# Filler matmuls between tensor-engine phases around chunks 2 and 3, and the normalisation of chunk 3 moved from the scalar engine to the vector engine

A Trainium2 kernel in raw Bass, reviewed for correctness before it was run.

## The reference

~~~python
import numpy as np
import jax
import jax.numpy as jnp
def _softmax(x, axis=-1):
    return jax.nn.softmax(x, axis=axis)
def _gelu(x):
    return jax.nn.gelu(x, approximate=True)
def _silu(x):
    return jax.nn.silu(x)
def _sigmoid(x):
    return jax.nn.sigmoid(x)
def _layernorm(x, axis=-1, eps=1e-05):
    m = jnp.mean(x, axis=axis, keepdims=True)
    v = jnp.var(x, axis=axis, keepdims=True)
    return (x - m) / jnp.sqrt(v + eps)
def _scatter_add(tgt, idx, src, axis=0):
    return tgt.at[idx].add(src)
def _segment_sum(src, seg, n):
    return jax.ops.segment_sum(src, seg, n)
kernel_name = 'mk_adaln_d1_jaxref_r2_c5599c'
def setup_inputs(seed: int=0):
    np.random.seed(seed)
    _w = jnp.asarray
    def _L0_attn_setup():
        import jax, jax.numpy as jnp
        import numpy as np
        DT = 0.01
        OMEGA_MAX = 100.0
        key = jax.random.key(seed)
        ks = jax.random.split(key, 7)
        B, T, D, M = (4, 2048, 512, 64)
        N = 2 * M
        u = jax.random.normal(ks[0], (B, T, D), dtype=jnp.float32)
        W_omega = jax.random.normal(ks[1], (M, D), dtype=jnp.float32) * 0.02
        b_omega = jnp.ones((M,), dtype=jnp.float32)
        W_zeta = jax.random.normal(ks[2], (M, D), dtype=jnp.float32) * 0.02
        b_zeta = jnp.zeros((M,), dtype=jnp.float32)
        W_B = jax.random.normal(ks[3], (N, D), dtype=jnp.float32) * (0.1 / np.sqrt(D))
        b_B = jnp.zeros((N,), dtype=jnp.float32)
        C = jax.random.normal(ks[4], (D, N), dtype=jnp.float32) * 0.01
        D_mat = jax.random.normal(ks[5], (D, D), dtype=jnp.float32) * 0.01
        return dict(u=u, W_omega=W_omega, b_omega=b_omega, W_zeta=W_zeta, b_zeta=b_zeta, W_B=W_B, b_B=b_B, C=C, D_mat=D_mat)
    _L0_attn_in = _L0_attn_setup()
    def _L0_ffn_setup():
        import jax, jax.numpy as jnp
        import numpy as np
        DIM = 512
        def _reference_tuple_inner(x, W_r, W_k, W_v, mu_r, mu_k):
            B, T, C = x.shape
            x_prev = jnp.concatenate([jnp.zeros((B, 1, C), x.dtype), x[:, :-1, :]], axis=1)
            xr = mu_r * x + (1.0 - mu_r) * x_prev
            xk = mu_k * x + (1.0 - mu_k) * x_prev
            r = jax.nn.sigmoid(jnp.einsum('btc,dc->btd', xr, W_r))
            k = jnp.einsum('btc,dc->btd', xk, W_k)
            k_act = jnp.square(jax.nn.relu(k))
            out = r * jnp.einsum('btc,dc->btd', k_act, W_v)
            new_state = x[:, -1, :]
            return (out, new_state)
        key = jax.random.key(seed)
        ks = jax.random.split(key, 6)
        B, T, C = (8, 1024, DIM)
        x = jax.random.normal(ks[0], (B, T, C), dtype=jnp.float32)
        s = 1.0 / np.sqrt(C)
        W_r = jax.random.uniform(ks[1], (C, C), jnp.float32, -s, s)
        W_k = jax.random.uniform(ks[2], (C, C), jnp.float32, -s, s)
        W_v = jax.random.uniform(ks[3], (C, C), jnp.float32, -s, s)
        mu_r = jax.random.uniform(ks[4], (C,), jnp.float32)
        mu_k = jax.random.uniform(ks[5], (C,), jnp.float32)
        return {'x': x, 'W_r': W_r, 'W_k': W_k, 'W_v': W_v, 'mu_r': mu_r, 'mu_k': mu_k}
    _L0_ffn_in = _L0_ffn_setup()
    _L0_c = _w((lambda *s: np.random.randn(*s).astype(np.float32) * 0.05)(4, 512))
    _L0_wmod = _w((lambda *s: np.random.randn(*s).astype(np.float32) * 0.05)(512, 6 * 512) * 512 ** (-0.5))
    _d = {'L0_attn_u': _L0_attn_in['u'], 'L0_attn_W_omega': _L0_attn_in['W_omega'], 'L0_attn_b_omega': _L0_attn_in['b_omega'], 'L0_attn_W_zeta': _L0_attn_in['W_zeta'], 'L0_attn_b_zeta': _L0_attn_in['b_zeta'], 'L0_attn_W_B': _L0_attn_in['W_B'], 'L0_attn_b_B': _L0_attn_in['b_B'], 'L0_attn_C': _L0_attn_in['C'], 'L0_attn_D_mat': _L0_attn_in['D_mat'], 'L0_ffn_W_r': _L0_ffn_in['W_r'], 'L0_ffn_W_k': _L0_ffn_in['W_k'], 'L0_ffn_W_v': _L0_ffn_in['W_v'], 'L0_ffn_mu_r': _L0_ffn_in['mu_r'], 'L0_ffn_mu_k': _L0_ffn_in['mu_k'], 'L0_c': _L0_c, 'L0_wmod': _L0_wmod}
    _x0 = _d['L0_attn_u']
    _d['L0_attn_u'] = jax.random.normal(jax.random.fold_in(jax.random.key(seed), 1), (4, 2048, 512), dtype=_x0.dtype)
    del _x0
    return _d
def reference(L0_attn_u, L0_attn_W_omega, L0_attn_b_omega, L0_attn_W_zeta, L0_attn_b_zeta, L0_attn_W_B, L0_attn_b_B, L0_attn_C, L0_attn_D_mat, L0_ffn_W_r, L0_ffn_W_k, L0_ffn_W_v, L0_ffn_mu_r, L0_ffn_mu_k, L0_c, L0_wmod):
    def _L0_attn_ref(u, W_omega, b_omega, W_zeta, b_zeta, W_B, b_B, C, D_mat):
        import jax, jax.numpy as jnp
        import numpy as np
        DT = 0.01
        OMEGA_MAX = 100.0
        B, T, D = u.shape
        M = W_omega.shape[0]
        omega = jax.nn.softplus(jnp.einsum('btd,md->btm', u, W_omega) + b_omega)
        omega = jnp.clip(omega, 0.0001, OMEGA_MAX)
        zeta = jax.nn.sigmoid(jnp.einsum('btd,md->btm', u, W_zeta) + b_zeta)
        A = omega * omega
        S = 1.0 / (1.0 + DT * DT * A)
        d = 1.0 - zeta
        F = jnp.einsum('btd,nd->btn', u, W_B) + b_B
        def step(x, inp):
            A_t, S_t, d_t, F_t = inp
            z = x[:, :M]
            y = x[:, M:]
            z_new = d_t * (S_t * z - DT * A_t * S_t * y)
            y_new = d_t * (DT * S_t * z + S_t * y)
            x_new = jnp.concatenate([z_new, y_new], axis=-1) + F_t
            return (x_new, x_new)
        x0 = jnp.zeros((B, 2 * M), dtype=u.dtype)
        tm = lambda a: jnp.swapaxes(a, 0, 1)
        _, xs = jax.lax.scan(step, x0, (tm(A), tm(S), tm(d), tm(F)))
        xs = jnp.swapaxes(xs, 0, 1)
        y = jnp.einsum('btn,dn->btd', xs, C) + jnp.einsum('bte,de->btd', u, D_mat)
        return y
    def _L0_ffn_ref(x, W_r, W_k, W_v, mu_r, mu_k):
        import jax, jax.numpy as jnp
        import numpy as np
        DIM = 512
        def _reference_tuple_inner(x, W_r, W_k, W_v, mu_r, mu_k):
            B, T, C = x.shape
            x_prev = jnp.concatenate([jnp.zeros((B, 1, C), x.dtype), x[:, :-1, :]], axis=1)
            xr = mu_r * x + (1.0 - mu_r) * x_prev
            xk = mu_k * x + (1.0 - mu_k) * x_prev
            r = jax.nn.sigmoid(jnp.einsum('btc,dc->btd', xr, W_r))
            k = jnp.einsum('btc,dc->btd', xk, W_k)
            k_act = jnp.square(jax.nn.relu(k))
            out = r * jnp.einsum('btc,dc->btd', k_act, W_v)
            new_state = x[:, -1, :]
            return (out, new_state)
        return _reference_tuple_inner(x, W_r, W_k, W_v, mu_r, mu_k)[0]
    x = L0_attn_u
    mod = (_silu(L0_c) @ L0_wmod).reshape(L0_c.shape[0], 6, 1, -1)
    sa, ca, ga, sb, cb, gb = (mod[:, 0], mod[:, 1], mod[:, 2], mod[:, 3], mod[:, 4], mod[:, 5])
    ga = (2 * (ga >= 0) - 1) * jnp.maximum(jnp.abs(ga), 0.25)
    gb = (2 * (gb >= 0) - 1) * jnp.maximum(jnp.abs(gb), 0.25)
    h = _layernorm(x, axis=-1) * (1 + ca) + sa
    x = x + ga * _L0_attn_ref(h, L0_attn_W_omega, L0_attn_b_omega, L0_attn_W_zeta, L0_attn_b_zeta, L0_attn_W_B, L0_attn_b_B, L0_attn_C, L0_attn_D_mat)
    h = _layernorm(x, axis=-1) * (1 + cb) + sb
    x = x + gb * _L0_ffn_ref(h, L0_ffn_W_r, L0_ffn_W_k, L0_ffn_W_v, L0_ffn_mu_r, L0_ffn_mu_k)
    return x
_drawn_inputs = setup_inputs
def setup_inputs(seed=0):
    import zlib
    import numpy as np
    out = dict(_drawn_inputs(seed))
    spreads = {'L0_attn_b_omega': (1.0, 0.6), 'L0_attn_b_zeta': (0.0, 0.8), 'L0_attn_b_B': (0.0, 0.8)}
    factors = {'L0_attn_W_omega': 8.0,
     'L0_attn_W_zeta': 8.0,
     'L0_attn_W_B': 8.0,
     'L0_attn_C': 8.0,
     'L0_ffn_W_r': 8.0,
     'L0_ffn_W_k': 3.042,
     'L0_ffn_W_v': 2.768,
     'L0_ffn_mu_r': 8.0,
     'L0_ffn_mu_k': 5.032}
    for name, (base, spread) in spreads.items():
        noise = np.random.default_rng([zlib.crc32(name.encode()), seed]).standard_normal(out[name].shape)
        drawn = base * np.exp(spread * noise) if base else spread * noise
        out[name] = jnp.asarray(drawn.astype(out[name].dtype))
    for name, factor in factors.items():
        out[name] = (out[name] * factor).astype(out[name].dtype)
    return out
~~~

## The kernel before

This version passed the check below.

Parts that the change does not touch are left out, as marked.

~~~python
from contextlib import ExitStack
import numpy as np
import concourse.bass as bass
from concourse import mybir
F32 = mybir.dt.float32
F32R = mybir.dt.float32r
ALU = mybir.AluOpType
ACT = mybir.ActivationFunctionType
B, T, D, M = 4, 2048, 512, 64
P = 128
KC = D // P
CHUNK, UNIT, HALF = 512, 256, 256
CPB = T // CHUNK
UPB = T // UNIT
NCHUNK, NUNIT = B * CPB, B * UPB
TPU, TPC = UNIT // P, CHUNK // P
TOP = 4
DT, OMEGA_MIN, OMEGA_MAX, EPS, GATE_MIN = 0.01, 1e-4, 100.0, 1e-5, 0.25
EXP_CAP = 1e30
A_K, A_R, B_K, B_R, FIRST_K, FIRST_R, SHIFT, NTAB = 0, 4, 8, 12, 16, 20, 24, 28
STEP_ZETA, STEP_OMEGA, STEP_RECIPROCAL = 1, 3, 5
STEP_PREFIX = STEP_RECIPROCAL + 11 + 4 * (TOP - 1) + 5 * ((HALF >> TOP).bit_length() - 1)
STEP_ROOTS = STEP_PREFIX + 6
STEPS = STEP_ROOTS + 2 * (TOP - 1) + 5
EDGES = 2 + 3 * (UPB - 1)
ACT_LN1 = (1, 2, 3, 4)
LAST = ((0, slice(0, D)), (1, slice(0, D // 2)), (1, slice(D // 2, D)))
WARM = (20, 8)
def build(nc, d):
    ctx = ExitStack()
    with ctx:
        def sb(name, shape, dt=F32):
            return ctx.enter_context(nc.sbuf_tensor(name, shape, dt))
        def sem(name):
            return ctx.enter_context(nc.semaphore(name))
# ... lines 36 to 80 left out
        with nc.sbuf_tensor("stage_mix", [P, 2, KC, D], F32) as stage_mix:
            pass
        mixs = [[sb(f"mix_{n}_{w}", [P, KC, UNIT], F32R) for w in ("hi", "lo")] for n in "kr"]
        with nc.sbuf_tensor("stage_kk", [P, KC, D], F32) as stage_kk:
            pass
        kks = [sb(f"kk_{m}", [P, KC, UNIT], F32R) for m in ("hi", "lo")]
        with nc.sbuf_tensor("stage_out", [P, KC, D], F32) as stage_out:
# ... lines 88 to 106 left out
        STAGE = {"sa": x2_a, "ca": x2_b, "proj": kk[:, :, :].rearrange("p a (c t) -> p (a c) t", c=2),
                 "wd": stage_out, "wc": xs, "ga": x2_a, "gb": mix_place, "cb": stage_mix[:, 1], "sb": mix_place,
                 "wk": stage_mix[:, 0], "wr": x2_b, "wv": stage_kk}
        def banks(name):
            return ctx.enter_context(nc.psum_tensor(name, [P, 2, 512], F32))
# ... lines 112 to 188 left out
        ROW = {"sa": f0_rows[:, 0, :], "ca": f0_rows[:, 1, :], "cb": f0_rows[:, 1, :], "sb": rt[0:B, 0, :]}
        MOD_PART = {"sa": 0, "ca": 1, "ga": 2, "sb": 3, "cb": 4, "gb": 5}
        WEIGHTS = {"proj": proj, "wd": wd, "wc": wc, "wk": wk, "wr": wr, "wv": wv}
        def h_done(q, k):
            return q * KC + k + 1 - (2 if q else 0)
        block = ctx.enter_context(nc.Block())
        @block.sync
        def _(sp):
            def x0_half(i):
                sp.dma_start(x_in[:, 2 * i:2 * i + 2, :], x_rows[0][:, 2 * i:2 * i + 2, :]).then_inc(s_x0[i], 16)
            def mod_in(what):
                sp.dma_start(STAGE[what][:, :, :], mod_piece(MOD_PART[what])).then_inc(s_in[what], 16)
# ... lines 201 to 216 left out
            sp.wait_ge(s_t1, KC)
            sp.dma_start(x_in[:, :, :], x_rows[1]).then_inc(s_xin, 16)
            mod_in("cb")
            sp.wait_ge(s_mod["gb"], 1)
# ... lines 221 to 240 left out
            sp.wait_ge(s_t1, 2 * KC)
            sp.dma_start(x_in[:, :, :], x_rows[2]).then_inc(s_xin, 16)
            sp.wait_ge(s_weight_hi["wr"], 1)
            sp.wait_ge(s_weight_lo["wr"], 1)
            sp.dma_start(x2[:, 2], x_units[2]).then_inc(s_x2in[2], 16)
            sp.wait_ge(s_t1, 3 * KC)
            sp.dma_start(x_in[:, :, :], x_rows[3]).then_inc(s_xin, 16)
            sp.sem_inc(s_stored, 16)
            for u in range(NUNIT):
# ... lines 250 to 256 left out
                if s % 2 == 1 and u // 2 + 4 < NCHUNK:
                    q = u // 2 + 4
                    sp.wait_ge(s_t1, q * KC)
                    sp.dma_start(x_in[:, :, :], x_rows[q]).then_inc(s_xin, 16)
                if u + 1 == NUNIT:
                    for n, (i, cols) in enumerate(LAST):
# ... lines 263 to 271 left out
        def _(pe):
# ... lines 273 to 308 left out
            def t2_blocks(u):
                pe.wait_ge(s_xn2, u * TPU + TPU)
                for k in range(KC):
# ... lines 312 to 315 left out
                    mm.then_inc(s_t2, 1)
            def keep_busy(bank, count):
                for _ in range(count):
                    pe.matmul(bank, warm[:, 0:P], warm[:, :], start=True, stop=True)
# ... lines 320 to 329 left out
            def rest_transposed_in(q):
                for k in (2, 3):
                    pe.wait_ge(s_h, h_done(q, k - 2))
                    t1_blocks(q, (k,))
            def transposed_at_once(q, banks, ks=range(KC)):
                for k in ks:
                    for i in range(TPC):
                        mm = pe.transpose(banks[k // 2][:, k % 2, i * P:(i + 1) * P],
                                          x_in[:, i, k * P:(k + 1) * P], ident[:, :])
                    mm.then_inc(s_t1, 1)
            def first_projections(q):
                pe.wait_ge(s_h_hi, q * KC + KC)
                for m in range(2):
                    product(ps_pt[:, m, :],
                            [[proj[w][:, k, m * P:(m + 1) * P] for k in range(KC)] for w in range(2)],
                            [[h[q][w][:, k, :] for k in range(KC)] for w in range(2)],
                            last=(s_h_lo, q * KC + KC), passes=((0, 0), (1, 0), (0, 1))).then_inc(s_p, 1)
            pe.wait_ge(s_warm, 1)
            keep_busy(ps_cd[:, 0, :], WARM[0])
            pe.wait_ge(s_silu, 2)
            modulation("sa", ps_tv[0:B, 0, :])
            modulation("ca", ps_tv[0:B, 1, :])
            pe.wait_ge(s_const, 48)
            row_to_columns("sa", ps_kr[:, 0, :])
            pe.wait_ge(s_xn1, 1)
            pe.wait_ge(s_xn1_rest, 1)
            transposed_at_once(0, (ps_pt, ps_cd), (0, 1))
            row_to_columns("ca", ps_kr[:, 1, :])
            transposed_at_once(0, (ps_pt, ps_cd), (2, 3))
            modulation("gb", ps_tv[0:B, 1, :])
            pe.wait_ge(s_weight_lo["proj"], 1)
            first_projections(0)
            modulation("ga", ps_tv[0:B, 0, :])
            pe.wait_ge(s_tab_h, 2)
            modulation("cb", ps_kr[0:B, 0, :])
            pe.wait_ge(s_weight_lo["wd"], 1)
            h_part(0, ps_cd)
            modulation("sb", ps_kr[0:B, 1, :])
            pe.wait_ge(s_pev, 1)
            pe.wait_ge(s_f0, 1)
            pe.wait_ge(s_xn1, 2)
            pe.wait_ge(s_row, 2)
            transposed_at_once(1, (ps_pt, ps_tv))
            pe.wait_ge(s_row_of["cb"], 1)
            pe.wait_ge(s_row_of["sb"], 1)
            h_part(1, ps_kr)
            pe.wait_ge(s_h, h_done(1, 3))
            row_to_columns("cb", ps_tv[:, 1, :])
            row_to_columns("sb", ps_tv[:, 0, :])
            pe.wait_ge(s_weight_lo["wc"], 1)
            pe.wait_ge(s_xs_first_hi, 1)
# ... lines 381 to 403 left out
                pe.wait_ge(s_mix_hi[1], u * 2 + 2)
                pe.wait_ge(s_mix_lo[1], u * 2 + 2)
                if banks is ps_kr:
                    pe.wait_ge(s_relu, u * 2 + 2)
                if u == 0:
                    pe.wait_ge(s_weight_lo["wr"], 1)
                for i in range(TPU):
                    product(banks[:, i, :],
                            [[mixs[1][w][:, k, i * P:(i + 1) * P] for k in range(KC)] for w in range(2)],
                            [[wr[w][:, k, :] for k in range(KC)] for w in range(2)]).then_inc(s_r, 1)
            def v_piece(out, i, cols):
                product(out,
                        [[kks[w][:, k, i * P:(i + 1) * P] for k in range(KC)] for w in range(2)],
                        [[wv[w][:, k, cols] for k in range(KC)] for w in range(2)]).then_inc(s_v, 1)
            def v_product(u):
                pe.wait_ge(s_kk_hi, u * 2 + 2)
                pe.wait_ge(s_kk_lo, u * 2 + 2)
                if u == 0:
                    pe.wait_ge(s_weight_lo["wv"], 1)
                if u == NUNIT - 1:
                    for n, (i, cols) in enumerate(LAST):
                        if n == 2:
                            pe.wait_ge(s_rv, u * TPU + TPU)
                        v_piece(last_v[n], i, cols)
                    return
                if u == NUNIT - 2:
                    pe.wait_ge(s_gated, NUNIT * TPU)
                elif u != 1:
                    pe.wait_ge(s_mix, u * 2 * KC + 4 * KC)
                else:
                    pe.wait_ge(s_rv, u * TPU + TPU)
                for i in range(TPU):
                    v_piece((ps_cd if u == NUNIT - 2 else ps_tv)[:, i, :], i, slice(0, D))
            def cd_product(u):
                pe.wait_ge(s_gated, u * TPU)
                h_part(u, ps_cd)
                pe.wait_ge(s_xs_hi, u // 2 + 1)
                pe.wait_ge(s_xs_lo, u // 2 + 1)
                states_part(u, ps_cd)
            def t1_first_half(q):
                pe.wait_ge(s_xn1, q + 1)
                if q == 2:
                    pe.wait_ge(s_zeta, 1)
                    pe.wait_ge(s_f0, 2)
                else:
                    pe.wait_ge(s_pev, q - 1)
                t1_blocks(q, (0, 1))
            def transposed_mixes_in(u):
                pe.wait_ge(s_rv, u * TPU)
                t2_blocks(u)
            pe.wait_ge(s_gated, 2 * TPU)
            k_product(0)
            transposed_mixes_in(1)
            r_product(0)
            v_product(0)
            t1_first_half(2)
            k_product(1)
            rest_transposed_in(2)
            r_product(1)
            projections(2)
            v_product(1)
            pe.wait_ge(s_xs_hi, 2)
            pe.wait_ge(s_xs_lo, 2)
            states_part(2, ps_cd)
            t1_first_half(3)
            pe.wait_ge(s_gated, 3 * TPU)
            h_part(3, ps_cd, (0,))
            pe.wait_ge(s_rv, 3 * TPU)
            t2_blocks(2)
            h_part(3, ps_cd, (1,))
            states_part(3, ps_cd)
            rest_transposed_in(3)
            for u in range(2, NUNIT):
                q = u // 2
                k_product(u)
                if u + 1 < NUNIT:
                    transposed_mixes_in(u + 1)
                if u % 2 == 0:
                    if q + 2 < NCHUNK:
                        projections(q + 2)
                    r_product(u)
                    if u + 2 < NUNIT:
                        cd_product(u + 2)
                else:
                    if u + 2 < NUNIT:
                        cd_product(u + 2)
                    if q + 3 < NCHUNK:
                        t1_first_half(q + 3)
                    r_product(u, ps_kr if u + 1 < NUNIT else ps_tv)
                    if q + 3 < NCHUNK:
                        rest_transposed_in(q + 3)
                v_product(u)
        @block.scalar
        def _(act):
            def sums1(q):
                act.wait_ge(s_xin, q * 16)
                for i in range(TPC):
                    act.activation(x_in[:, i, :], x_in[:, i, :], ACT.Identity, accum_out=sum1[:, i:i + 1])\
                       .then_inc(s_sum1, 1)
                act.wait_ge(s_sum1, (ACT_LN1.index(q) + 1) * TPC)
                act.activation(neg_mean1[:, :], sum1[:, :], ACT.Identity, scale=-1.0 / D).then_inc(s_mean1, 1)
            def squares(x, neg_mean, scratch, out, count, s_sq, tiles):
                for i in tiles:
                    if count + i >= 2:
                        act.wait_ge(s_sq, count + i - 1)
                    act.activation(scratch[:, i % 2, :], x[:, i, :], ACT.Square, bias=neg_mean[:, i:i + 1],
                                   accum_out=out[:, i:i + 1]).then_inc(s_sq, 1)
            def squares1(q, tiles=range(TPC)):
                act.wait_ge(s_mean1, q + 1)
                squares(x_in, neg_mean1, square_out1, sq1, q * TPC, s_sq1, tiles)
            def statistics2(u):
                act.wait_ge(s_x2, u * TPU + TPU)
# ... lines 516 to 518 left out
                squares(x2[:, u % 4], neg_mean2[:, u % 2], square_out2, sq2[:, u % 2], u * TPU, s_sq2, range(TPU))
            def normalise1(q, tiles=range(TPC)):
                act.wait_ge(s_norm_bias1, q + 1)
                for i in tiles:
                    mm = act.activation(x_in[:, i, :], x_in[:, i, :], ACT.Identity, bias=norm_bias1[:, i:i + 1],
                                        scale=rstd1[:, i:i + 1])
                mm.then_inc(s_xn1, 1)
            def h_blocks(q, ks):
                if q % CPB == 0:
# ... lines 528 to 530 left out
                for k in ks:
                    act.wait_ge(s_t1, q * KC + k + 1)
                    src = ps_tv if q == 1 and k >= 2 else ps_pt
                    act.activation(h_full[:, k, :], src[:, k % 2, :], ACT.Identity,
                                   bias=cur_h[:, KC + k:KC + k + 1], scale=cur_h[:, k:k + 1]).then_inc(s_h, 1)
            def h_high(q, ks):
                if q >= 2:
                    act.wait_ge(s_cd, q * TPC - TPC)
                for k in ks:
                    if q == 0 and k >= 2:
                        act.wait_ge(s_h_rest, k - 1)
                    else:
                        act.wait_ge(s_h, h_done(q, k))
                    act.activation(h[q % 2][0][:, k, :], h_full[:, k, :], ACT.Identity).then_inc(s_h_hi, 1)
            def angles_first():
# ... lines 546 to 548 left out
                for to, cols in halves:
                    mm = act.activation(om_exp[to, :], ps_pt[lower, 0, cols], ACT.Abs, bias=scan_bias[lower, 0:1])
                mm.then_inc(s_abs, 1)
                for to, cols in halves:
                    act.activation(ze[to, :], ps_pt[upper, 0, cols], ACT.Exp, bias=scan_bias[upper, 1:2])
                act.wait_ge(s_abs, 1)
                act.activation(om_exp[:, :], om_exp[:, :], ACT.Exp, scale=-1.0).then_inc(s_wexp, 1)
                for to, cols in halves:
                    mm = act.activation(om_pos[to, :], ps_pt[lower, 0, cols], ACT.Relu, bias=scan_bias[lower, 0:1])
                mm.then_inc(s_pev, 1)
                act.wait_ge(s_wexp, 1)
                act.activation(om_exp[:, :], om_exp[:, :], ACT.Ln, bias=1.0).then_inc(s_softln, 1)
            lower, upper = slice(0, M), slice(M, 2 * M)
            halves = [(slice(n * M, n * M + M), slice(n * HALF, (n + 1) * HALF)) for n in range(2)]
            def omega_out(q):
                act.wait_ge(s_rec, (q - 1) * STEPS + STEP_RECIPROCAL)
                act.wait_ge(s_p, q * 2 + 1)
                for to, cols in halves:
                    act.activation(om_pos[to, :], ps_pt[lower, 0, cols], ACT.Relu, bias=scan_bias[lower, 0:1])
                    act.activation(om_exp[to, :], ps_pt[lower, 0, cols], ACT.Abs, bias=scan_bias[lower, 0:1])
            def zeta_out(q):
                for to, cols in halves:
                    mm = act.activation(ze[to, :], ps_pt[upper, 0, cols], ACT.Exp, bias=scan_bias[upper, 1:2])
                mm.then_inc(s_zeta, 1)
            def b_out(q):
                act.wait_ge(s_p, q * 2 + 2)
                for to, cols in halves:
                    act.activation(f0[to, q % 2, 0, :], ps_pt[lower, 1, cols], ACT.Identity,
                                   bias=scan_bias[lower, 2:3])
                    mm = act.activation(f0[to, q % 2, 1, :], ps_pt[upper, 1, cols], ACT.Identity,
                                        bias=y_bias[upper, :], scale=1.0 / DT)
                mm.then_inc(s_pev, 1)
            def projections_out(q):
                omega_out(q)
# ... lines 583 to 604 left out
            def states_out(q):
# ... lines 606 to 613 left out
                if q:
                    act.wait_ge(s_cd, q * TPC)
                act.wait_ge(s_xs, q + 1)
                act.activation(xss[0][:, :], xs[:, :], ACT.Identity).then_inc(s_xs_hi, 1)
# ... lines 618 to 634 left out
            def mix_high(u, n):
# ... lines 636 to 639 left out
                for j in range(2):
                    act.wait_ge(s_mix, u * 2 * KC + KC * j + 2 * n + 2)
                    act.activation(mixs[n][0][:, 2 * j:2 * j + 2, :], mix[n][:, 2 * j:2 * j + 2, :], ACT.Identity)\
                       .then_inc(s_mix_hi[n], 1)
# ... lines 644 to 661 left out
            def tanh(u):
                act.wait_ge(s_out, u * TPU + TPU)
                src = ps_kr if u + 1 < NUNIT else ps_tv
                for i in range(TPU):
                    act.wait_ge(s_r, u * TPU + i + 1)
# ... lines 667 to 690 left out
            act.activation(y_bias[:, :], scan_bias[:, 3:4], ACT.Identity, scale=1.0 / DT).then_inc(s_y_bias, 1)
            mod_row_out("sa", ps_tv[0:B, 0, :])
            normalise1(0, (0, 1))
            weight_high("proj")
            mod_row_out("ca", ps_tv[0:B, 1, :])
            h_blocks(0, (0, 1))
            h_high(0, range(KC))
            weight_high("wd")
            row_out("gb", ps_tv[0:B, 1, :], kk[0:B, 1, :])
            weight_high("wc")
            angles_first()
            squared_angle(0)
            row_out("ga", ps_tv[0:B, 0, :], kk[0:B, 0, :])
            sums1(1)
            mod_row_out("cb", ps_kr[0:B, 0, :])
            squares1(1)
            weight_high("wk")
            normalise1(1)
            weight_high("wr")
            mod_row_out("sb", ps_kr[0:B, 1, :])
            h_blocks(1, range(KC))
            h_high(1, range(KC))
            states_out_first()
            sums1(2)
            statistics2(0)
            omega_out(1)
            squares1(2, (0, 1))
            shifted(0)
            mix_high(0, 0)
            squares1(2, (2, 3))
            weight_high("wv")
            statistics2(1)
            mix_high(0, 1)
            zeta_out(1)
            relu(0)
            shifted(1)
            relu_squared(0)
            softplus_parts(1)
            mix_high(1, 0)
            squared_angle(1)
            normalise1(2)
            tanh(0)
            h_blocks(2, (0, 1))
            mix_high(1, 1)
            h_high(2, (0, 1))
            relu(1)
            h_blocks(2, (2, 3))
            h_high(2, (2, 3))
            relu_squared(1)
            sums1(3)
            squares1(3)
            omega_out(2)
            zeta_out(2)
            softplus_parts(2)
            states_out(1)
            squared_angle(2)
            b_out(2)
            tanh(1)
            normalise1(3)
            statistics2(2)
            h_blocks(3, (0, 1))
            shifted(2)
            mix_high(2, 0)
            h_high(3, (0, 1))
            mix_high(2, 1)
            h_blocks(3, (2, 3))
            h_high(3, (2, 3))
            statistics2(3)
            for u in range(2, NUNIT):
                q = u // 2
                next_mix, next_cd, next_t1 = u + 1 < NUNIT, u + 2 < NUNIT, q + 3 < NCHUNK
                relu(u)
                if next_mix:
                    shifted(u + 1)
                if u % 2 == 0:
                    relu_squared(u)
                    if next_mix:
                        mix_high(u + 1, 0)
                    if q + 3 in ACT_LN1:
                        sums1(q + 3)
                        squares1(q + 3)
                    if next_cd:
                        states_out(q + 1)
                    tanh(u)
                    if next_mix:
                        mix_high(u + 1, 1)
                    if q + 2 < NCHUNK:
                        projections_out(q + 2)
                        softplus_parts(q + 2)
                        squared_angle(q + 2)
                    if next_cd:
                        statistics2(u + 2)
                    if next_t1:
                        normalise1(q + 3)
                else:
                    relu_squared(u)
# ... lines 787 to 800 left out
        def _(dve):
# ... lines 802 to 826 left out
            def mixes(u):
# ... lines 828 to 851 left out
                for j in range(2):
                    dve.wait_ge(s_prev, u * 2 + j + 1)
                    if j == 1:
                        dve.tensor_copy(last_n[:, :],
                                        ps_tv[:, :, :].rearrange("p a (c t) -> p (a c) t", c=2)[:, :, UNIT - 1])\
                           .then_inc(s_edge, 1)
                        yield
                    for n, alpha in ((0, A_K), (1, A_R)):
                        for c in range(2):
                            k = 2 * j + c
                            dve.scalar_tensor_tensor(mix[n][:, k, :], ps_tv[:, j, c * UNIT:(c + 1) * UNIT],
                                                     cur_m[:, alpha + k:alpha + k + 1], mix[n][:, k, :],
                                                     ALU.mult, ALU.add).then_inc(s_mix, 1)
                            yield
            def residual(u, banks=ps_cd, gated=xn2):
                b, r = u // UPB, u % 4
                if u % UPB == 0:
                    dve.wait_ge(s_gate_a, b * 16 + 16)
                if gated is xn2 and u:
                    dve.wait_ge(s_t2, u * KC)
                for i in range(TPU):
                    dve.wait_ge(s_cd, u * TPU + i + 1)
                    dve.tensor_tensor(gated[:, i, :], banks[:, i, :], gate_a[:, :], ALU.mult).then_inc(s_gated, 1)
                    yield
                dve.wait_ge(s_x2in[r], u // 4 * 16 + 16)
                for i in range(TPU):
                    dve.wait_ge(s_gated, u * TPU + i + 1)
                    dve.scalar_tensor_tensor(x2[:, r, i, :], gated[:, i, :], 1.0, x2[:, r, i, :], ALU.mult, ALU.add,
                                             accum_out=sum2[:, u % 2, i:i + 1]).then_inc(s_x2, 1)
                    yield
            def normalise2(u):
                dve.wait_ge(s_rstd2, u + 1)
                for i in range(TPU):
                    dve.tensor_scalar(xn2[:, i, :], x2[:, u % 4, i, :], neg_mean2[:, u % 2, i:i + 1],
                                      rstd2[:, u % 2, i:i + 1], ALU.add, ALU.mult).then_inc(s_xn2, 1)
                    yield
            def statistics1(q):
                dve.wait_ge(s_xin, q * 16)
                dve.wait_ge(s_norm_bias1, q)
                done = (q - sum(c < q for c in ACT_LN1)) * TPC
                for i in range(TPC):
                    dve.bn_stats(bn_parts[:, i, :], x_in[:, i, :]).then_inc(s_bn, 1)
                    yield
                for i in range(TPC):
                    dve.wait_ge(s_bn, done + i + 1)
                    dve.bn_aggr(bn[:, i, :], bn_parts[:, i, :]).then_inc(s_sq1, 1)
                    yield
                dve.wait_ge(s_sq1, q * TPC + TPC)
                dve.tensor_scalar(neg_mean1[:, :], bn[:, :, 0], -1.0, None, ALU.mult).then_inc(s_mean1, 1)
                yield
            def gated_tanh(u):
                if u % UPB == 0:
                    dve.wait_ge(s_gate_b, u // UPB * 16 + 16)
                for i in range(TPU):
                    dve.wait_ge(s_rt, u * TPU + TPU + i + 1)
                    dve.scalar_tensor_tensor(rt[:, i, :], rt[:, i, :], 1.0, gate_b[:, :], ALU.add, ALU.mult)\
                       .then_inc(s_rvg, 1)
                    yield
            def read_out(u):
                for i in range(TPU):
                    dve.wait_ge(s_v, u * TPU + i + 1)
                    dve.wait_ge(s_rvg, u * TPU + i + 1)
                    src = ps_cd if u == NUNIT - 2 else ps_tv
                    dve.tensor_tensor(rt[:, i, :], src[:, i, :], rt[:, i, :], ALU.mult).then_inc(s_rv, 1)
                    yield
            def add_out(u):
                for i in range(TPU):
                    dve.wait_ge(s_rv, u * TPU + TPU + i + 1)
                    dve.tensor_tensor(x2[:, u % 4, i, :], x2[:, u % 4, i, :], rt[:, i, :], ALU.add).then_inc(s_out, 1)
                    yield
            def last_out():
                u = NUNIT - 1
                for n, (i, cols) in enumerate(LAST):
                    dve.wait_ge(s_v, u * TPU + n + 1)
                    dve.wait_ge(s_rvg, u * TPU + i + 1)
                    dve.tensor_tensor(rt[:, i, cols], last_v[n], rt[:, i, cols], ALU.mult).then_inc(s_rv, 1)
                    dve.wait_ge(s_rv, u * TPU + TPU + n + 1)
                    dve.tensor_tensor(x2[:, u % 4, i, cols], x2[:, u % 4, i, cols], rt[:, i, cols], ALU.add)\
                       .then_inc(s_out, 1)
            def tmp(t, *shape):
                n = int(np.prod(shape))
                if len(shape) == 3:
                    return t[:, 0:n].rearrange("p (a b c) -> p a b c", a=shape[0], b=shape[1])
                return t[:, 0:n].rearrange("p (a b) -> p a b", a=shape[0])
            def recurrence(q):
                base, s, f = q * STEPS, q % CPB, f0[:, q % 2]
                def after(n):
# ... lines 939 to 941 left out
                else:
                    dve.wait_ge(s_pev, 1)
                dve.tensor_scalar(ze[:, :], ze[:, :], EXP_CAP, 1.0, ALU.min, ALU.add).then_inc(s_rec, 1)
                yield
# ... lines 946 to 966 left out
                if q > 1:
                    dve.wait_ge(s_pev, q)
                dve.tensor_tensor(hf, h2, f1[:, 1, :], ALU.mult).then_inc(s_rec, 1)
                yield
# ... lines 971 to 1097 left out
            def run(*steps):
                for g in steps:
                    for _ in g:
                        pass
            def take(steps, count):
                for _ in range(count):
                    next(steps, None)
# ... lines 1105 to 1132 left out
            def mixer_table():
                shift = tab_m[:, :, SHIFT:SHIFT + KC]
                then(dve.tensor_scalar(one_minus_mu[:, :, :], mu[:, :, :], -1.0, 1.0, ALU.mult, ALU.add))
                columns("cb", ps_tv[:, 1, :], cb1[:, :, :], 1.0, s_tab_m)
                columns("sb", ps_tv[:, 0, :], shift, 0.0, s_tab_m)
                yield
                after_prep()
# ... lines 1140 to 1163 left out
            def weight_low(what):
# ... lines 1165 to 1169 left out
                else:
                    low(lo[:, :, :], src[:, :, :], hi[:, :, :], s_weight_lo[what])
            for i in range(TPC):
                dve.wait_ge(s_x0[i // 2], 16)
                dve.bn_stats(bn_parts[:, i, :], x_in[:, i, :]).then_inc(s_bn, 1)
            for i in range(TPC):
                dve.wait_ge(s_bn, i + 1)
                dve.bn_aggr(bn[:, i, :], bn_parts[:, i, :]).then_inc(s_sq1, 1)
            dve.wait_ge(s_sq1, TPC)
            dve.tensor_scalar(neg_mean1[:, :], bn[:, :, 0], -1.0, None, ALU.mult).then_inc(s_mean1, 1)
            dve.wait_ge(s_mean1, 1)
            dve.wait_ge(s_rstd1, 1)
            for i in (2, 3):
                mm = dve.tensor_scalar(x_in[:, i, :], x_in[:, i, :], neg_mean1[:, i:i + 1], rstd1[:, i:i + 1],
                                       ALU.add, ALU.mult)
            mm.then_inc(s_xn1_rest, 1)
# ... lines 1186 to 1199 left out
            def input_of_scan(q):
                dve.wait_ge(s_p, q * 2 + 2)
                for n in range(2):
                    to, cols = slice(n * M, n * M + M), slice(n * HALF, (n + 1) * HALF)
                    dve.tensor_scalar(f0[to, q, 0, :], ps_pt[0:M, 1, cols], scan_bias[0:M, 2:3], None, ALU.add)
                    mm = dve.tensor_scalar(f0[to, q, 1, :], ps_pt[M:2 * M, 1, cols], 1.0 / DT, y_bias[M:2 * M, :],
                                           ALU.mult, ALU.add)
                mm.then_inc(s_f0, 1)
# ... lines 1208 to 1210 left out
            rec, later = recurrence(0), recurrence(1)
            take(rec, 38)
            beside(rec, gates(), 3)
            run(rec)
            for half, s_hi, s_lo in ((0, s_xs_first_hi, s_xs_first_lo), (1, s_xs_hi, s_xs_lo)):
                run(h_low(1, (2 * half, 2 * half + 1)))
                cols = slice(half * HALF, (half + 1) * HALF)
                dve.wait_ge(s_hi, 1)
                low(xss[1][:, cols], xs[:, cols], xss[0][:, cols], s_lo)
            run(residual(0))
            run(mixer_table())
            half_low("wk", 0)
            run(normalise2(0))
            half_low("wk", 1)
            first_residual = residual(1, ps_kr, rt)
            take(first_residual, 2)
            run(mixes(0))
            run(mix_low(0, 0))
            run(first_residual)
            weight_low("wr")
            run(mix_low(0, 1))
            run(normalise2(1))
            weight_low("wv")
            dve.wait_ge(s_cols["cb"], 1)
            input_of_scan(1)
            dve.wait_ge(s_f0, 2)
            run(mixes(1))
            run(k_low(0))
            take(later, 12)
            run(mix_low(1, 0))
            take(later, 7)
            beside(later, gated_tanh(0), 1)
            run(mix_low(1, 1))
            beside(later, read_out(0), 1)
            beside(later, h_low(2, (0, 1)), 1)
            take(later, 4)
            beside(later, h_low(2, (2, 3)), 1)
            beside(later, add_out(0), 1)
            beside(later, k_low(1), 2)
            run(later)
            later = recurrence(2)
            take(later, 3)
            run(states_low(1))
            take(later, 2)
            run(residual(2))
            run(gated_tanh(1))
            run(read_out(1))
            run(normalise2(2))
            take(later, 3)
            run(mixes(2))
            run(mix_low(2, 0))
            beside(later, residual(3), 1)
            beside(later, add_out(1), 1)
            run(mix_low(2, 1))
            beside(later, h_low(3, (0, 1)), 1)
            run(normalise2(3))
            beside(later, h_low(3, (2, 3)), 1)
            rec = later
            for u in range(2, NUNIT):
                q, b, s = u // 2, u // UPB, u % UPB
                next_mix, next_cd, next_t1 = u + 1 < NUNIT, u + 2 < NUNIT, q + 3 < NCHUNK
                if s + 1 == UPB and next_mix:
                    new_columns(b + 1, tab_m, cur_m, s_cur_m)
                if u % 2 == 0:
                    if u > 2:
                        beside(rec, read_out(u - 1), 2)
                        beside(rec, add_out(u - 1), 2)
                    if next_t1 and q + 3 not in ACT_LN1:
                        beside(rec, statistics1(q + 3), 1)
                    elif not next_t1:
                        run(rec)
                    if next_mix:
                        beside(rec, mixes(u + 1), 1)
                    beside(rec, k_low(u), 2)
                    run(rec)
                    rec = recurrence(q + 2) if q + 2 < NCHUNK else iter(())
                    if next_mix:
                        run(mix_low(u + 1, 0))
                    if next_cd:
                        run(states_low(q + 1))
                    run(gated_tanh(u))
                    if next_mix:
                        run(mix_low(u + 1, 1))
                    take(rec, 1)
                    if next_cd:
                        run(residual(u + 2))
                    take(rec, 2)
                    out_of_banks = read_out(u)
                    take(out_of_banks, 1)
                    take(rec, 2)
                    run(out_of_banks)
                    if next_cd:
                        beside(rec, normalise2(u + 2), 1)
                    take(rec, 4)
                else:
                    if s // 2 + 3 == CPB and next_t1:
# ... lines 1307 to 1326 left out
        def _(pool):
# ... lines 1328 to 1333 left out
            def rstd1_of(q):
                if q in ACT_LN1:
                    rstd_of(sq1, var1, rstd1, q, s_sq1, s_var1, s_rstd1)
                else:
                    pool.wait_ge(s_sq1, q * TPC + TPC)
                    pool.tensor_scalar(var1[:, :], bn[:, :, 1], 1.0, EPS, ALU.mult, ALU.add).then_inc(s_var1, 1)
                    pool.wait_ge(s_var1, q + 1)
                    pool.tensor_tensor(rstd1[:, :], var1[:, :], minus_half[:, :], ALU.pow).then_inc(s_rstd1, 1)
                pool.wait_ge(s_rstd1, q + 1)
                pool.wait_ge(s_mean1, q + 1)
                pool.tensor_tensor(norm_bias1[:, :], neg_mean1[:, :], rstd1[:, :], ALU.mult).then_inc(s_norm_bias1, 1)
            def rstd2_of(u):
                rstd_of(sq2[:, u % 2], var2[:, u % 2], rstd2[:, u % 2], u, s_sq2, s_var2, s_rstd2)
# ... lines 1347 to 1362 left out
def kernel(**inputs):
# ... lines 1364 to 1370 left out
    arrays = {
# ... lines 1372 to 1374 left out
        "scan_bias": np.ascontiguousarray(np.stack(
            [np.tile(v, 2) for v in (a("attn_b_omega"), a("attn_b_zeta"), b_b[:M], b_b[M:])], axis=1)),
# ... lines 1377 to 1385 left out
    dram = {k: nc.dram_tensor(f"in_{k}", v.shape, F32, kind="ExternalInput").ap() for k, v in arrays.items()}
    dram["gate_rows"] = nc.dram_tensor("gate_rows", [2, B, D], F32, kind="Internal").ap()
    dram["out"] = nc.dram_tensor("out", [B * T, D], F32, kind="ExternalOutput").ap()
# ... lines 1389 to 1392 left out
~~~

## The change

The change aims to keep the tensor engine's clock warm across three waits in the transition to the steady loop. It issues short runs of dummy matmuls into PSUM banks whose contents have already been read out. It also takes `normalise1(3)` off the busy scalar engine. The vector engine does that work instead as `normalise1_beside(3)`, interleaved with the start of `recurrence(2)`, using the same `rstd1` and `norm_bias1`.

~~~diff
--- before.py
+++ after.py
@@ -436,8 +436,11 @@
                     v_piece((ps_cd if u == NUNIT - 2 else ps_tv)[:, i, :], i, slice(0, D))
             def cd_product(u):
                 pe.wait_ge(s_gated, u * TPU)
                 h_part(u, ps_cd)
+                if u == 4:
+                    pe.wait_ge(s_mix, 4 * 2 * KC)
+                    keep_busy(ps_tv[:, 0, :], 12)
                 pe.wait_ge(s_xs_hi, u // 2 + 1)
                 pe.wait_ge(s_xs_lo, u // 2 + 1)
                 states_part(u, ps_cd)
             def t1_first_half(q):
@@ -461,8 +464,10 @@
             rest_transposed_in(2)
             r_product(1)
             projections(2)
             v_product(1)
+            pe.wait_ge(s_pev, 3)
+            keep_busy(ps_pt[:, 0, :], 14)
             pe.wait_ge(s_xs_hi, 2)
             pe.wait_ge(s_xs_lo, 2)
             states_part(2, ps_cd)
             t1_first_half(3)
@@ -475,8 +480,11 @@
             rest_transposed_in(3)
             for u in range(2, NUNIT):
                 q = u // 2
                 k_product(u)
+                if u == 2:
+                    pe.wait_ge(s_h, h_done(3, 3))
+                    keep_busy(ps_pt[:, 0, :], 11)
                 if u + 1 < NUNIT:
                     transposed_mixes_in(u + 1)
                 if u % 2 == 0:
                     if q + 2 < NCHUNK:
@@ -745,9 +753,8 @@
             states_out(1)
             squared_angle(2)
             b_out(2)
             tanh(1)
-            normalise1(3)
             statistics2(2)
             h_blocks(3, (0, 1))
             shifted(2)
             mix_high(2, 0)
@@ -898,8 +905,16 @@
                     yield
                 dve.wait_ge(s_sq1, q * TPC + TPC)
                 dve.tensor_scalar(neg_mean1[:, :], bn[:, :, 0], -1.0, None, ALU.mult).then_inc(s_mean1, 1)
                 yield
+            def normalise1_beside(q):
+                dve.wait_ge(s_norm_bias1, q + 1)
+                for i in range(TPC):
+                    mm = dve.tensor_scalar(x_in[:, i, :], x_in[:, i, :], rstd1[:, i:i + 1], norm_bias1[:, i:i + 1],
+                                           ALU.mult, ALU.add)
+                    if i + 1 == TPC:
+                        mm.then_inc(s_xn1, 1)
+                    yield
             def gated_tanh(u):
                 if u % UPB == 0:
                     dve.wait_ge(s_gate_b, u // UPB * 16 + 16)
                 for i in range(TPU):
@@ -1248,10 +1263,13 @@
             beside(later, add_out(0), 1)
             beside(later, k_low(1), 2)
             run(later)
             later = recurrence(2)
+            normalise_tiles_of_3 = normalise1_beside(3)
+            take(normalise_tiles_of_3, 3)
             take(later, 3)
             run(states_low(1))
+            run(normalise_tiles_of_3)
             take(later, 2)
             run(residual(2))
             run(gated_tanh(1))
             run(read_out(1))
~~~

## The check

The check is the build for the chip, then a run in the instruction-level simulator with its race detector on. The run must end, and the outputs must be finite and agree with the reference within bounds. The ways it can end:

A. it passes
B. a data race: two accesses to the same memory (SBUF, PSUM or DRAM) that nothing orders, a PSUM bank conflict among them
C. a semaphore race: a wait that different increments can meet, or an increment or clear that is not ordered with a wait and can change what the wait sees
D. deadlock or hang: instructions wait on each other for ever, whether the build finds the cycle, the simulator stops, or the run times out
E. NaN or inf turns up in an output or on the way
F. wrong values: finite, but they differ from the reference by more than the check allows
G. a read of memory that was never written or still holds another tile's data, or an access out of bounds
H. the build refuses the kernel: no space, an operand or instruction that the hardware rules do not allow, or a check of the builder such as low-precision accumulation
I. the chip stops the program with an error

## The review, before the run

**Filler after `v_product(1)` (least trust).** The new lines are `pe.wait_ge(s_pev, 3)` and `keep_busy(ps_pt[:, 0, :], 14)`. The wait is meant to say that `projections(2)` has been read out of `ps_pt`. The increments of `s_pev` are these:
- Chunk 0: `angles_first` adds one, giving 1.
- Chunk 1: ACT runs `omega_out(1)` and `zeta_out(1)`, which raises `s_zeta`. The B part goes to DVE in `input_of_scan(1)`, which raises `s_f0`. Nothing visible is added to `s_pev`, so it stays 1.
- Chunk 2: `b_out(2)` adds one, giving 2.
- Chunk 3: `projections_out(3)` gives 3.

Other waits agree with this count. The recurrence uses `if q > 1: dve.wait_ge(s_pev, q)`, so chunk 2 means 2. `t1_first_half(3)` overwrites `ps_pt` after `pe.wait_ge(s_pev, q - 1)`, which is also 2. If chunk 1 raised `s_pev` as well, both of those would be too weak, yet the previous version passed with them.

The third increment therefore needs chunk 3 on ACT. `omega_out(3)` waits `s_p >= 7`, and `projections(2)` leaves `s_p` at 6. `projections(3)` is issued by PE in the loop at `u == 2` (`q + 2 == 3`), after the new wait in PE's own stream. PE would be waiting for something only its own later instructions can cause.

The other engines cannot break the cycle:
- DVE stops in `residual(2)` at `dve.wait_ge(s_cd, 5)`, because `states_part(2)` lies behind the PE wait.
- ACT passes `b_out(2)` and `tanh(1)`, then stops in `statistics2(2)` on `s_x2 >= 6`, which `residual(2)` supplies.
- GpSimd cannot evacuate PSUM.

An escape would need an `s_pev` increment in the left-out lines, landing after `b_out(2)` without PE. None fits the existing waits.

**Filler in `cd_product(4)`.** `mixes` raises `s_mix` by 8 per unit, so 32 means `mixes(3)` has finished reading `ps_tv`. `v_product(2)` uses the same bound, 16 + 16. Of PE, `mixes(3)` needs `t2_blocks(3)` and earlier work, all of which PE has already issued. Safe.

**Filler at `u == 2`.** `h_done(3, 3)` is 14, which means ACT has read every block of chunk 3 from `ps_pt`. `projections(3)` rewrites the bank later. Safe.

**`warm`.** Its allocation is not shown. If its bytes were shared with a later tensor, the fillers could race or read that tensor's data. All three new uses lie at or after the blocked wait.

**`normalise1_beside(3)`.**
- It waits `s_norm_bias1 >= 4`. The pool computes that after `rstd1`, which follows the ACT squares of `x_in`, so ACT reads come before the in-place DVE writes.
- `s_xn1` rises once, on the last tile. In-order DVE completion covers the first three tiles. The count becomes 4, as `t1_first_half(3)` expects.
- ACT's third increment comes before `sums1(3)`, so the order across the two engines is fixed.
- `rstd1` and `norm_bias1` are rewritten for chunk 4 only after s_xn1, s_t1, the DMA and s_xin, so there is no reuse hazard.
- The early DVE wait can be met without anything behind the blocked PE wait. `rest_transposed_in(2)` gives `s_t1 = 12`, the load follows, then `sums1(3)` and `squares1(3)`.
- The formula `x * rstd + norm_bias` equals the ACT form. The scalars are `[P, 1]` fp32 and the shapes match.

**Races before the stop.** No new PSUM write precedes the blocked wait, and the new SBUF writes are ordered as above.

Chances: A 3%, B 2%, C 1%, D 92%, E 0.5%, F 0.5%, G 0.5%, H 0.5%, I 0%.

Forecast: D

## The result

The version deadlocked.

~~~text
DeadlockException: Deadlock detected!
simulate(): machine quiescent with 42 timeline(s) still parked — deadlock:
  core 0 I-107: parked on SemWait { wait: SyncWait { sync_type: semaphore, id: 172, ant_name: Some("s_t1"), wait_mode: sem_ge_imm, wait_value: Some(16), wait_reg: None }, receive_overhead_ns: 0 }
  core 0 I-12541: parked on SemWait { wait: SyncWait { sync_type: semaphore, id: 195, ant_name: Some("s_sq2"), wait_mode: sem_ge_imm, wait_value: Some(6), wait_reg: None }, receive_overhead_ns: 35 }
  core 0 I-12543: parked on DeviceAcquire { device: Engine { engine: Pool, component: WAIT_STAGE }, role: OTHER, parts: DeviceParts { mask: 65535, mode: 0 } }
  core 0 I-12545: parked on DeviceAcquire { device: Engine { engine: Pool, component: WAIT_STAGE }, role: OTHER, parts: DeviceParts { mask: 65535, mode: 0 } }
  core 0 I-12547: parked on DeviceAcquire { device: Engine { engine: Pool, component: WAIT_STAGE }, role: OTHER, parts: DeviceParts { mask: 65535, mode: 0 } }
  core 0 I-12549: parked on DeviceAcquire { device: Engine { engine: Pool, component: WAIT_STAGE }, role: OTHER, parts: DeviceParts { mask: 65535, mode: 0 } }
  core 0 I-12551: parked on DeviceAcquire { device: Engine { engine: Pool, component: WAIT_STAGE }, role: OTHER, parts: DeviceParts { mask: 65535, mode: 0 } }
  core 0 I-12553: parked on DeviceAcquire { device: Engine { engine: Pool, component: WAIT_STAGE }, role: OTHER, parts: DeviceParts { mask: 65535, mode: 0 } }
  core 0 I-6171: parked on SemWait { wait: SyncWait { sync_type: semaphore, id: 193, ant_name: Some("s_x2"), wait_mode: sem_ge_imm, wait_value: Some(6), wait_reg: None }, receive_overhead_ns: 8 }
  core 0 I-6173: parked on DeviceAcquire { device: Engine { engine: Activation, component: WAIT_STAGE }, role: OTHER, parts: DeviceParts { mask: 65535, mode: 0 } }
  core 0 I-805: parked on DeviceAcquire { device: Engine { engine: PE, component: WAIT_STAGE }, role: OTHER, parts: DeviceParts { mask: 65535, mode: 0 } }
  core 0 I-805: parked on SemWait { wait: SyncWait { sync_type: semaphore, id: 177, ant_name: Some("s_pev"), wait_mode: sem_ge_imm, wait_value: Some(3), wait_reg: None }, receive_overhead_ns: 29 }
  core 0 I-806: parked on DeviceAcquire { device: Engine { engine: PE, component: WAIT_STAGE }, role: OTHER, parts: DeviceParts { mask: 65535, mode: 0 } }
  core 0 I-807: parked on DeviceAcquire { device: Engine { engine: PE, component: WAIT_STAGE }, role: OTHER, parts: DeviceParts { mask: 65535, mode: 0 } }
[cut]
~~~

## The repair

A later version passed the same check. Against the failing version:

~~~diff
--- before.py
+++ after.py
@@ -459,19 +459,19 @@
             transposed_mixes_in(1)
             r_product(0)
             v_product(0)
             t1_first_half(2)
             k_product(1)
             rest_transposed_in(2)
             r_product(1)
             projections(2)
             v_product(1)
-            pe.wait_ge(s_pev, 3)
+            pe.wait_ge(s_zeta, 2)
             keep_busy(ps_pt[:, 0, :], 14)
             pe.wait_ge(s_xs_hi, 2)
             pe.wait_ge(s_xs_lo, 2)
             states_part(2, ps_cd)
             t1_first_half(3)
             pe.wait_ge(s_gated, 3 * TPU)
             h_part(3, ps_cd, (0,))
             pe.wait_ge(s_rv, 3 * TPU)
             t2_blocks(2)
~~~

## Why

**The fault.** After `v_product(1)` the change adds `pe.wait_ge(s_pev, 3)` and `keep_busy(ps_pt[:, 0, :], 14)`. The wait asks for one increment more than can exist at that point.

**Increments of `s_pev`:**
- Chunk 0: `angles_first` adds one (1).
- Chunk 1: none is visible. ACT calls `omega_out(1)` and `zeta_out(1)`, and the latter raises `s_zeta`. The remaining read of `ps_pt` is DVE's `input_of_scan(1)`, which raises `s_f0`.
- Chunk 2: `b_out(2)` adds one (2).
- Chunk 3: `projections_out(q + 2)`, called at `u == 2` where `q` is 1, should give 3. Its body is partly left out.

The older waits use the same numbering. The recurrence has `dve.wait_ge(s_pev, q)` for `q > 1`, and `t1_first_half` has `pe.wait_ge(s_pev, q - 1)`, which is 2 for chunk 3.

**Code order on PE.** The waiter is the new line, followed by `states_part(2, ps_cd)`, `t1_first_half(3)` and the loop. `projections(3)` comes at `u == 2`. The third increment needs that product, because `omega_out(3)`, the first step of `projections_out(3)`, waits for `s_p` to reach 7 and `projections(2)` leaves it at 6. PE therefore waits for a result of its own later instructions.

**The other engines close the loop earlier:**
- **DVE:** `residual(2)` waits for `s_cd` at 5. That should come from `states_part(2)`, behind PE's wait. DVE's own line falls in the cut part of the message, and the body of `states_part` is left out, so this link is inferred.
- **ACT:** after `b_out(2)` and `tanh(1)`, `statistics2(2)` waits for `s_x2` at 2 × 2 + 2 = 6, which `residual(2)` would supply. The message shows this wait. `projections_out(3)` comes later in ACT's stream.
- **Pool:** it is parked on `s_sq2` at 6, the value `rstd2_of(2)` needs from `statistics2(2)`.
- **Sync:** it is parked on `s_t1` at 16, its wait before loading chunk 4. The last four of those increments come from chunk 3's transposes, behind PE's wait.

**Which wait is I-805.** PE's I-805 waits for `s_pev` at 3. `t1_first_half(4)` has the same value, but it follows all of chunk 3's transposes. With `s_t1` still short of 16, I-805 cannot be that one, so it is the new wait.

**The repair.** It changes one line, to `pe.wait_ge(s_zeta, 2)`, and the version then passes. `zeta_out(1)` and `zeta_out(2)` each add one to `s_zeta`, so 2 is reached by chunk 2. ACT issues `zeta_out(2)` before `states_out(1)` and before the blocked `statistics2(2)`.

It is a cure, not a silencer. The fillers write only `ps_pt[:, 0, :]`. For chunk 2 the visible readers of that bank after `projections(2)` are `omega_out(2)` and `zeta_out(2)`, in that order on ACT's in-order queue, and the increment sits on the last of them. `b_out(2)` reads `ps_pt[:, 1, :]`, a different bank, so PE need not wait for it.

By the count above, `pe.wait_ge(s_pev, 2)` would probably also end the deadlock, at the cost of a later start (not run).

**Unrelated.** The other two fillers and the move to `normalise1_beside(3)` are unchanged in the passing version, so they did not cause the stop.

**Not settled.** The message does not print the value of `s_pev`; ACT had stopped beyond `b_out(2)` while PE still waited for 3, which by the code puts it at 2. The evidence does not show whether the fillers save time.

## On a chip

Yes: the engines run separate instruction streams that meet only through semaphores, so PE would wait on `s_pev` for ever and the run would end in an execution timeout. This rests on the code and on the Trainium skill page "Debugging Trainium Hangs", which names unsatisfiable semaphore waits as a cause of hangs; it was not run on a chip.

## The review in hindsight

The review was right, and the step that decided it was counting `s_pev` by its increments instead of by chunk number. Chunk 1 sends its reads through `s_zeta` and `s_f0`, so chunk 2 brings the count to 2 and the third increment belongs to chunk 3. The review checked that count against two older waits, `dve.wait_ge(s_pev, q)` and `pe.wait_ge(s_pev, q - 1)`. It then placed `projections(3)` behind the new wait on PE.

Its prediction that ACT would stop "in `statistics2(2)` on `s_x2 >= 6`" matches the semaphore and the value in the tool's line. The stop it gave for DVE, on `s_cd` at 5, is neither confirmed nor denied, since that part of the message is cut.

It found the other two fillers and the moved normalisation safe, and the passing version keeps them unchanged.

## What to carry to other kernels

When a new wait is added on a shared counter, list every increment in order and do not take the value from the chunk index, because one chunk may signal through another semaphore. Then check that the increment which satisfies the wait does not depend on an instruction later in the waiting engine's own stream. For filler work into a PSUM bank, list the last read of that bank by each engine, check that the wait covers all of them, and check that nothing later still needs what the filler overwrites. A wait on a later, unrelated event delays the filler or, as here, may depend on the waiting engine itself.
